# A change to a kernel

A Trainium2 kernel in raw Bass. Each change is traced through the code before it is run; then its result is given, and at the end why.

## The inputs

From the reference program:

~~~python
kernel_name = 'mk_flamingo_gated_d1_seqx_r4_2de49d'
~~~

The reference program's inputs, by name, type and shape:

~~~text
x: float32 [2, 1024, 256]
ctx_768: float32 [2, 64, 192]
mask_1x1xSxS2_bk0: bool [1, 1, 1024, 64]
g_xattn: float32 [1]
g_ffn: float32 [1]
L0_xattn_ln_gamma: float32 [256]
L0_xattn_ln_beta: float32 [256]
L0_xattn_Wq: float32 [256, 1024]
L0_xattn_Wkv: float32 [192, 2048]
L0_xattn_Wo: float32 [1024, 256]
L0_xattn_bo: float32 [256]
L0_ffn_gate_w: float32 [16, 256]
L0_ffn_w1: float32 [16, 256, 512]
L0_ffn_w2: float32 [16, 512, 256]
~~~

## The kernel

This version passes the check below. Parts that the changes do not touch are left out, as marked.

~~~python
from contextlib import ExitStack
import concourse.bass as bass
from concourse import mybir
F32 = mybir.dt.float32
F32R = mybir.dt.float32r
BF16 = mybir.dt.bfloat16
F16 = mybir.dt.float16
U32 = mybir.dt.uint32
I32 = mybir.dt.int32
U8 = mybir.dt.uint8
ALU = mybir.AluOpType
ACT = mybir.ActivationFunctionType
AX = mybir.AxisListType
P = 128
# ... lines 15 to 20 stand in the diff
HEADS, HDIM = 16, 64
INNER = HEADS * HDIM
HC = INNER // P
HK = HEADS * KEYS
HALF = HK // 2
EXPERTS, FF = 16, 512
FC = FF // P
CAPACITY = int(1.25 * TOKENS * 2 / EXPERTS)
SLOT_TILES = -(-CAPACITY // P)
SLOTS = [min(P, CAPACITY - P * j) for j in range(SLOT_TILES)]
ROW = DIM + 2
TOKEN, WEIGHT = DIM, DIM + 1
RING = 6
GATHERS = 5
DUMMY = SLOT_TILES * P
EPS = 1e-5
MASKED = 1e30
SCALE = HDIM ** -0.5
class Count:
    def __init__(self, engine, sem):
        self.engine, self.sem, self.k = engine, sem, 0
    def done(self, instruction):
        self.k += 1
        instruction.then_inc(self.sem, 1)
        self.engine.wait_ge(self.sem, self.k)
    def mark(self, instruction):
        self.k += 1
        instruction.then_inc(self.sem, 1)
    def sync(self):
        wait(self.engine, self.sem, self.k)
def exists(t, n=TILES):
    return 0 <= t < n
def wait(engine, sem, value):
    if value > 0:
        engine.wait_ge(sem, value)
def build(nc, x, ctx_in, mask, g_xattn, g_ffn, ln_gamma, ln_beta, wq, wkv, wo, bo, gate_w, w1, w2, out):
# ... lines 57 to 63 left out
    with ExitStack() as held:
        def sb(name, shape, dt=F32):
            return held.enter_context(nc.sbuf_tensor(name, shape, dt))
        def pb(name, shape, dt=F32):
            return held.enter_context(nc.psum_tensor(name, shape, dt))
        def sem(name):
            return held.enter_context(nc.semaphore(name))
# ... lines 71 to 80 left out
        score_t = sb("score_t", [P, 2 * DC * BATCH * HK], F32R)
# ... lines 82 to 85 left out
        ident = sb("ident", [P, P])
        ident_b = sb("ident_b", [P, P], BF16)
        before = sb("before", [P, P], BF16)
# ... lines 89 to 92 left out
        power = sb("power", [P, TILES])
# ... lines 94 to 97 left out
        tgates = sb("tgates", [P, 2])
# ... lines 99 to 110 left out
        x_all = sb("x_all", [P, TILES, DIM])
# ... lines 112 to 115 left out
        ln_c = sb("ln_c", [P, TILES])
        ln_d = sb("ln_d", [P, TILES])
        ln_r = sb("ln_r", [P, TILES])
        ln_nb = sb("ln_nb", [P, TILES])
# ... lines 120 to 137 stand in the diff
        gexp = sb("gexp", [P, 2, EXPERTS])
        gden = sb("gden", [P, 2, EXPERTS])
        prob = sb("prob", [P, 2, EXPERTS])
        prob0 = sb("prob0", [P, 2, EXPERTS])
# ... lines 142 to 146 left out
        both = sb("both", [P, 2, EXPERTS], BF16)
# ... lines 148 to 174 left out
        def x_hl(p, k):
            n, at = DC * CAPACITY, 4 * FC * CAPACITY
            return value_t[:, at + (2 * p + k) * n:at + (2 * p + k + 1) * n].rearrange("p (c s) -> p c s", c=DC)
        ps_scores = pb("ps_scores", [P, 4, 512])
        ps_pT = pb("ps_pT", [P, 2, 512])
        ps_out = pb("ps_out", [P, 512])
# ... lines 181 to 187 stand in the diff
            return bank.rearrange("p (a e) -> p a e", a=2)
        def h_at(t, h):
            if t == 0:
                return h_first[:, 2 * h:2 * h + 2]
# ... lines 192 to 196 left out
        ld_ctx, ld_wv, ld_wo = (sem(f"ld_{n}") for n in ("ctx", "wv", "wo"))
        ld_wk = [sem(f"ld_wk{n}") for n in range(2)]
        ld_wq = [sem(f"ld_wq{n}") for n in range(2)]
        ld_x = [sem(f"ld_x{n}") for n in range(3)]
        ld_gate, ld_small, ld_mask = (sem(f"ld_{n}") for n in ("gate", "small", "mask"))
        consts, diag0, idle_ready = sem("consts"), sem("diag0"), sem("idle_ready")
        gate_centred, rows_sent = sem("gate_centred"), sem("rows_sent")
        filled, out_act, out_dve = sem("filled"), sem("out_act"), sem("out_dve")
        gates_ready, mask_ready = sem("gates_ready"), sem("mask_ready")
        stats1_ready, ln1_ready = sem("stats1_ready"), sem("ln1_ready")
        z1_ready, z1_turned, xn_ready, xn_split = sem("z1_ready"), sem("z1_turned"), sem("xn_ready"), sem("xn_split")
        scored, centred, low_ready, exped0, exped1 = (sem(n) for n in ("scored", "centred", "low_ready", "exped0", "exped1"))
        norm_ready, normed = sem("norm_ready"), sem("normed")
# ... lines 210 to 216 stand in the diff
        dispatched = [sem(f"dispatched{k}") for k in range(2)]
        dve_done, routing_done, pool_done = sem("dve_done"), sem("routing_done"), sem("pool_done")
        w1_loaded = [sem(f"w1_loaded{k}") for k in range(2)]
        w2_loaded = [sem(f"w2_loaded{k}") for k in range(2)]
        w1_high, w1_low, w2_high, w2_low = (sem(n) for n in ("w1_high", "w1_low", "w2_high", "w2_low"))
        fetched = [sem(f"fetched{k}") for k in range(GATHERS)]
        added = [sem(f"added{k}") for k in range(2)]
        xg_turned, x_high, x_low = sem("xg_turned"), sem("x_high"), sem("x_low")
        h_made, h_act, h_high, h_low = sem("h_made"), sem("h_act"), sem("h_high"), sem("h_low")
        y_made, y_ready, y_lowered, y_last = sem("y_made"), sem("y_ready"), sem("y_lowered"), sem("y_last")
        JOBS = [("ctx", 0)] + [("kr", n) for n in range(2)]
        JOBS += [("kt", 0), ("gate", 0), ("kt", 1)] + [("q", n) for n in range(HC // 2)]
        JOBS += [("score", n) for n in range(4)] + [("vr", n) for n in range(2)]
        N_FIRST = len(JOBS)
        JOBS += [("score", n) for n in range(4, 6)] + [("vt", n) for n in range(2)] + [("score", n) for n in range(6, HC)]
        N_KEYS = len(JOBS)
        JOBS += [("value", n) for n in range(HC)]
# ... lines 234 to 248 stand in the diff
            jobs_after = jobs_after or JOBS_AFTER
            for s in range(-2, end):
                step(s, s % 2, s // 2)
                if job:
                    for n in jobs_after.get(s, ()):
                        job(n, *JOBS[n])
# ... lines 255 to 260 left out
        def _(sp):
# ... lines 262 to 289 left out
            def step(s, j, i):
# ... lines 291 to 301 left out
            def fetch(e):
                if exists(e, EXPERTS):
# ... lines 304 to 306 left out
                    at, r = e * TOKENS, e % GATHERS
# ... lines 308 to 326 left out
        def _(pool):
# ... lines 328 to 353 left out
            def first_norms(a, b):
# ... lines 355 to 365 left out
                pool.tensor_scalar(ln_nb[:, a:b], la, -1.0, None, ALU.mult).then_inc(ln1_ready, 1)
            first_norms(0, X_FIRST)
            def mark_tokens(r):
                if r >= RING // 2:
                    dispatch_done(pool, r - RING // 2)
                at = 2 * r % RING
                done.done(pool.tensor_tensor(z2[:, at:at + 2, :, TOKEN].bitcast(I32), token[:, 2 * r:2 * r + 2, None].to_broadcast([P, 2, 2]),
                                             zeros[:, 0:4].bitcast(I32).rearrange("p (k q) -> p k q", k=2), ALU.add))
            def dispatch(r, k, choices=(0, 1)):
                pool.wait_ge(z2_ready, 2 * r + k + 1)
                for q in choices:
                    pool.indirect_dma_start(padded, bass.IndirectOffsetOnAxis(ap=slot_row[:, r % 2, k, q:q + 1], axis=0),
                                            z2[:, (2 * r + k) % RING, q], None).then_inc(dispatched[r % 2], 16)
# ... lines 379 to 388 stand in the diff
                def split():
                    t, p = s + 1, (j + 1) % 2
                    if exists(t):
                        pool.wait_ge(xn_ready, t + 1)
                        wait(pool, scored, 2 * (t - 1))
# ... lines 394 to 443 stand in the diff
            pool.memset(sent[:, :], 0.0).then_inc(rows_sent, 1)
            for k in range(2):
                pool.wait_ge(x1_stored[k], 16 * TILES // 2)
            pool.wait_ge(spare_stored, 16)
            for e in range(EXPERTS):
                j, i, r = e % 2, e // 2, e % GATHERS
                pool.wait_ge(fetched[r], 48 * (e // GATHERS + 1))
                wait(pool, added[(j + 1) % 2], SLOT_TILES * 16 * (i + j))
                for k in range(SLOT_TILES):
# ... lines 453 to 456 left out
                    pool.indirect_dma_start(out, bass.IndirectOffsetOnAxis(ap=xg[0:SLOTS[k], r, k, TOKEN:TOKEN + 1].bitcast(U32), axis=0),
                                            y[0:SLOTS[k], j, k], None, compute_op=ALU.add).then_inc(added[j], 16)
# ... lines 459 to 461 left out
        def _(act):
# ... lines 463 to 465 left out
            def job(n, kind, a):
# ... lines 467 to 472 left out
                elif kind in ("kr", "vr"):
                    at = a * INNER // 2
                    op = act.activation(kv_rows[0:HDIM, 0 if kind == "kr" else 1, at:at + INNER // 2], bank[0:HDIM], ACT.Copy)
                elif kind in ("kt", "vt"):
# ... lines 477 to 481 left out
                    op = act.activation(to, bank[0:HDIM].rearrange("p (c b m) -> p c b m", c=4, b=BATCH), ACT.Copy,
                                        scale=-SCALE if kind == "kt" else 1.0)
# ... lines 484 to 493 left out
                op.then_inc(out_act, 1)
            for n in range(N_FIRST):
                job(n, *JOBS[n])
            def copy_probs(t):
# ... lines 498 to 513 stand in the diff
                act.activation(x1T[:, :, :].rearrange("p c n -> p (c n)"), ps_x1T, ACT.Copy).then_inc(x1T_ready, 1)
            def gate_exp(t):
                p = t % 2
                act.wait_ge(ln2_ready, t + 1)
# ... lines 518 to 536 stand in the diff
                    wait(act, xn_split, t)
                    for c in range(DC):
# ... lines 539 to 546 stand in the diff
                    for n, (a, _) in enumerate(NORMS):
                        if t == a:
# ... lines 549 to 572 stand in the diff
            act.wait_ge(gated, TILES)
            act.activation(act_scratch[:, :], minus[:, :], ACT.Gelu)
            def rows_high(t, j):
                if exists(t, EXPERTS):
                    act.wait_ge(xg_turned, t + 1)
                    act.activation(x_hl(j, 0), ps_pT[:, :, 0:CAPACITY], ACT.Copy).then_inc(x_high, 1)
            def expert(e, j, i):
# ... lines 580 to 596 left out
                def result(k):
                    if exists(e, EXPERTS):
                        act.wait_ge(y_made, SLOT_TILES * e + k + 1)
                        act.activation(y[0:SLOTS[k], j, k], y_tile(e, k)[0:SLOTS[k]], ACT.Copy,
                                       scale=xg[0:SLOTS[k], e % GATHERS, k, WEIGHT:WEIGHT + 1]).then_inc(y_ready, 1)
# ... lines 602 to 611 left out
                if exists(e, EXPERTS):
                    act.wait_ge(y_made, SLOT_TILES * (e + 1))
                    wait(act, y_last, e)
                    act.activation(y_low[:, :], y_tile(e, 2)[SLOTS[2]:], ACT.Copy,
                                   scale=xg[SLOTS[2]:, e % GATHERS, 2, WEIGHT:WEIGHT + 1]).then_inc(y_lowered, 1)
            expert_steps(expert)
        @block.vector
        def _(dve):
            done = Count(dve, dve_done)
            def job(n, kind, a):
# ... lines 622 to 629 left out
                elif kind in ("kr", "vr"):
                    at = a * INNER // 2
# ... lines 632 to 684 left out
            link = Count(dve, routing_done)
            def counts_of(r):
                dve.wait_ge(counted, r + 1)
                for k in range(2):
                    op = dve.tensor_tensor(rsel[:, k], chosen[:, k],
# ... lines 690 to 702 stand in the diff
                if route:
                    dve.wait_ge(gated_read, r * 2 + 2)
                if place:
                    dve.wait_ge(counts_read, r + 1)
# ... lines 707 to 725 stand in the diff
                    if r >= 2:
                        dispatch_done(dve, r - 2)
                    dve.scalar_tensor_tensor(slot_row[:, r % 2], top_i[:, :, 0:2], float(TOKENS), rank[:, :, :], ALU.mult, ALU.add
                                             ).then_inc(slots_ready, 1)
                    link.mark(dve.tensor_tensor(running[:, :], running[:, :], both[:, 1], ALU.add))
                if exists(t3):
                    dve.wait_ge(x1_ready, t3 + 1)
# ... lines 733 to 738 left out
                if exists(t3):
                    wait(dve, ln2_ready, t3 - 1)
                    dve.bn_aggr(mv2[:, p3], stats2[:, :]).then_inc(stats2_ready, 1)
# ... lines 742 to 744 left out
                if exists(t1):
                    done.sync()
                    dve.wait_ge(exped1, t1 + 1)
                    done.mark(dve.reciprocal(row_inv[:, :], row_sum[:, p1]))
                low(1)
                if route:
                    link.sync()
                    link.mark(dve.scalar_tensor_tensor(den[:, :, :], top[:, :, 0:1], 1e-6, top[:, :, 1:2], ALU.add, ALU.add))
                if exists(t1):
                    nan = nan_row[:, t1 % PER_BATCH:t1 % PER_BATCH + 1]
# ... lines 755 to 763 stand in the diff
                    link.sync()
                    link.mark(dve.tensor_tensor(chosen[:, :, :, :],
                                                iota_f[:, None, None, :].to_broadcast([P, 2, 2, EXPERTS]),
                                                top_i[:, :, 0:2, None].to_broadcast([P, 2, 2, EXPERTS]),
# ... lines 768 to 770 left out
                if exists(t):
                    src = [ps_scores[:, h].rearrange("p (n k) -> p n k", k=KEYS) for h in range(2)]
                    dve.wait_ge(scored, 2 * t + 1)
                    done.mark(dve.tensor_reduce(row_low[:, 0:8], src[0], AX.X, ALU.min))
                if route:
                    link.sync()
                    with nc.allow_low_precision(reason="counts of 0, 1 and 2 are exact"):
                        dve.tensor_reduce(both[:, :, :], chosen[:, :, :, :].rearrange("p k q e -> p k e q"), AX.X, ALU.add
# ... lines 779 to 786 stand in the diff
                    dve.tensor_reduce(row_low[:, 8:HEADS], src[1], AX.X, ALU.min).then_inc(low_ready, 1)
                if route:
                    at = 2 * r % RING
# ... lines 790 to 796 stand in the diff
                    link.mark(dve.reciprocal(prob0[:, :, :], gden[:, :, :]))
                if begin:
                    link.sync()
                    dve.tensor_scalar(prob[:, :, :], prob0[:, :, :], -1.0, None, ALU.max).then_inc(gated_read, 2)
                if route:
                    counts_of(r)
                if 0 <= s <= 1:
                    if s == 0:
                        dve.wait_ge(ld_x[2], 16)
                    stats(TILES // 2 + 4 * s, TILES // 2 + 4 * s + 4)
# ... lines 807 to 827 stand in the diff
                link.done(dve.reciprocal(prob0[:, a:b, :], gden[:, a:b, :]))
                dve.tensor_scalar(prob[:, a:b, :], prob0[:, a:b, :], -1.0, None, ALU.max).then_inc(gated_read, b - a)
                dve.wait_ge(gated_read, 2 * r + b)
                for k in range(a, b):
                    link.mark(dve.max(top[:, k], prob[:, k]))
            def find(a, b):
                link.sync()
                for k in range(a, b):
                    link.mark(dve.max_index(top_i[:, k], top[:, k], prob[:, k]))
            def choose(r, a, b):
                n = b - a
                link.done(dve.tensor_tensor(chosen[:, a:b, :, :], iota_f[:, None, None, :].to_broadcast([P, n, 2, EXPERTS]),
                                            top_i[:, a:b, 0:2, None].to_broadcast([P, n, 2, EXPERTS]), ALU.is_equal))
# ... lines 841 to 846 stand in the diff
                link.mark(dve.scalar_tensor_tensor(z2[:, at + a:at + b, :, WEIGHT], top[:, a:b, 0:2], tgates[:, 1:2],
                                                   rden[:, a:b, :].to_broadcast([P, n, 2]), ALU.mult, ALU.mult))
            def place(r, a, b, n):
                dve.wait_ge(counts_read, n)
                link.done(dve.tensor_reduce(rank[:, a:b, :], rsel[:, a:b, :, :], AX.X, ALU.add))
                dispatch_done(dve, r - 2)
                dve.scalar_tensor_tensor(slot_row[:, r % 2, a:b], top_i[:, a:b, 0:2], float(TOKENS), rank[:, a:b, :], ALU.mult, ALU.add
                                         ).then_inc(slots_ready, 1)
                for k in range(a, b):
                    link.done(dve.tensor_tensor(running[:, :], running[:, :], both[:, k], ALU.add))
            def counts_of_one(k):
                dve.wait_ge(counted, PAIRS + k)
# ... lines 859 to 899 stand in the diff
                if exists(t, EXPERTS):
                    dve.wait_ge(x_high, t + 1)
                    dve.tensor_tensor(x_hl(j, 1), ps_pT[:, :, 0:CAPACITY], x_hl(j, 0).bitcast(F32), ALU.subtract).then_inc(x_low, 1)
            def expert(e, j, i):
# ... lines 904 to 907 left out
                if exists(t, EXPERTS):
                    for h in range(2):
                        fs, n = slice(2 * h, 2 * h + 2), 2 * P
                        dve.wait_ge(h_act, 2 * t + h + 1)
                        wait(dve, y_made, SLOT_TILES * (t - 1))
# ... lines 913 to 939 left out
        def _(pe):
            def job(n, kind, a):
# ... lines 942 to 955 left out
                elif kind in ("kr", "vr"):
# ... lines 957 to 962 left out
                    at = (INNER if kind == "vr" else 0) + a * INNER // 2
                    pe.matmul(bank, ctxT[:, 0], wkv_a[:, at:at + INNER // 2], start=True, stop=False)
                    op = pe.matmul(bank, ctxT[0:CTX - P, 1], wkv_b[:, at:at + INNER // 2], start=False, stop=True)
                elif kind in ("kt", "vt"):
# ... lines 967 to 969 left out
                    for q in range(4):
                        at = (4 * a + q) * P
                        op = pe.transpose(bank[:, q * P:(q + 1) * P], kv_rows[:, 0 if kind == "kt" else 1, at:at + P], ident[:, :])
                elif kind == "q":
                    if a % 2 == 0:
                        pe.wait_ge(ld_wq[a // 2], 16)
                    for q in range(2):
                        for c in range(DC):
                            at = (2 * a + q) * P
# ... lines 979 to 1003 left out
            def keep_busy(n):
                for _ in range(n):
                    pe.matmul(ps_misc[:, :], idle_rows[:, 0:P], idle_rows, start=True, stop=True)
# ... lines 1007 to 1012 left out
            PARTS = ((0, 0), (1, 0), (0, 1))
            def batch_of(t):
                return t // PER_BATCH
            def turn_probs(t):
                if t == 0:
                    pe.wait_ge(out_act, N_JOBS)
                    pe.wait_ge(out_dve, N_JOBS)
                    pe.wait_ge(consts, CONSTS)
                pe.wait_ge(normed, t + 1)
                for h in range(2):
                    wait(pe, p_low, 2 * (t - 1) + h + 1)
# ... lines 1024 to 1030 stand in the diff
                    pe.wait_ge(out_act, N_KEYS)
                    pe.wait_ge(out_dve, N_KEYS)
                    pe.wait_ge(mask_ready, 1)
                if h == 0:
                    pe.wait_ge(xn_split, t + 1)
                    wait(pe, centred, t)
                else:
                    wait(pe, exped1, t)
# ... lines 1039 to 1042 left out
                for c in range(DC):
                    for a, b in PARTS:
                        last = c == DC - 1 and (a, b) == PARTS[-1]
                        mv = score_w[b][:, c, batch_of(t), HALF * h:HALF * (h + 1)]
                        op = pe.matmul(dst, xn[:, t % 2, a, c], mv, start=False, stop=last)
                op.then_inc(scored, 1)
            def turn_x1(t):
                pe.wait_ge(x1_ready, t + 1)
                wait(pe, x1T_ready, t)
                for c in range(DC):
                    op = pe.transpose(ps_x1T[:, c * P:(c + 1) * P], x1[:, t % 2, c * P:(c + 1) * P], ident[:, :])
                op.then_inc(x1_turned, 1)
            def router(t):
                pe.wait_ge(x1T_ready, t + 1)
                wait(pe, gated, t)
                for c in range(DC):
# ... lines 1059 to 1065 stand in the diff
                    if c in between:
# ... lines 1067 to 1073 stand in the diff
                if r >= LATE_PAIR:
                    pe.wait_ge(centred, TILES)
                    wait(pe, counts_read, r)
                else:
                    wait(pe, gated, 2 * r + 3)
                pe.wait_ge(chosen_ready, r + 1)
                to = count_bank(r)
                for k in range(2):
                    pe.matmul(to[:, k], ones_b[:, :], running[:, :], start=True, stop=False)
                    if k == 1:
                        pe.matmul(to[:, k], ones_b[:, :], both[:, 0], start=False, stop=False)
                    op = pe.matmul(to[:, k], before[:, :], both[:, k], start=False, stop=True)
                op.then_inc(counted, 1)
            def count_one(k):
                wait(pe, counts_read, PAIRS - 1 + k)
                pe.wait_ge(chosen_ready, PAIRS + k)
                to = count_bank(PAIRS - 1)
# ... lines 1091 to 1116 stand in the diff
                    wait(pe, xn_ready, t)
# ... lines 1118 to 1136 stand in the diff
                if exists(t, EXPERTS):
                    wait(pe, x_low, t)
                    pe.wait_ge(fetched[t % GATHERS], 48 * (t // GATHERS + 1))
                    for k in range(SLOT_TILES):
# ... lines 1141 to 1161 left out
            def second_product(e, j, i):
                if exists(e, EXPERTS):
# ... lines 1164 to 1177 left out
                    at = P * (SLOT_TILES - 1)
# ... lines 1179 to 1216 left out
~~~

## The check

Each version is built for the chip and then run in the instruction-level simulator with its race detector on. The run must end, and the outputs must be finite and agree with the reference within bounds. A version can fail by a data race, a semaphore race, a deadlock, NaN or inf, wrong values, a read of memory that it has not written, or a refusal by the build. The simulator fills memory that was never written with NaN and refuses most reads of bytes that still belong to an earlier tile.

## Change 1, to the kernel above

~~~diff
--- before.py
+++ after.py
@@ -15,6 +15,8 @@
 BATCH, SEQ, DIM = 2, 1024, 256
 TOKENS = BATCH * SEQ
 TILES = TOKENS // P
+LAST = TILES - 1
+DEEP = 3
 PER_BATCH = SEQ // P
 DC = DIM // P
 KEYS, CTX = 64, 192
@@ -120,18 +122,20 @@
         z1 = sb("z1", [P, DIM])
         xn_full = sb("xn_full", [P, DC, P])
         xn = sb("xn", [P, 2, 2, DC, P], F32R)
-        probs = sb("probs", [P, 2, HEADS, KEYS])
+        probs = sb("probs", [P, DEEP, HEADS, KEYS])
         row_low = sb("row_low", [P, HEADS])
         row_sum = sb("row_sum", [P, 2, HEADS])
         row_inv = sb("row_inv", [P, HEADS])
         norm = sb("norm", [P, 2, HEADS])
         pT = sb("pT", [P, 2, HC, P], F32R)
-        kv_rows = probs[:, :, :, :].rearrange("p a n k -> p a (n k)")
+        pT_late = score_t[:, 6 * 1024:].rearrange("p (k c n) -> p k c n", k=2, c=HC)
+        kv_rows = probs[:, 0:2].rearrange("p a n k -> p a (n k)")
         idle_rows = zeros[:, :].bitcast(BF16)
         x1 = sb("x1", [P, 2, DIM])
         stats2 = sb("stats2", [P, 6])
         mv2 = sb("mv2", [P, 2, 2])
         l2 = sb("l2", [P, 2, 3])
+        shift = sb("shift", [P, 2, 1])
         eps_c = sb("eps_c", [P, 1])
         z2 = sb("z2", [P, RING, 2, ROW])
         x1T = wq_sb[:, 0, 0:DC * P].rearrange("p (c n) -> p c n", c=DC)
@@ -181,7 +185,10 @@
         ps_misc = pb("ps_misc", [P, 512])
         ps_x1T = ps_scores[:, 3, 0:DIM]
         ps_zT = ps_misc[:, 0:DIM]
-        ps_attn = ps_out[:, 0:DIM]
+        def attn_of(t):
+            return ps_out[:, t % 2 * DIM:(t % 2 + 1) * DIM]
+        def pT_of(t, k):
+            return pT_late[:, k] if t in (LAST - 2, LAST) else pT[:, k]
         ps_logits = ps_scores[:, 2, 0:32].rearrange("p (a e) -> p a e", a=2)
         def count_bank(r):
             bank = ps_scores[:, 0, 0:32] if r >= LATE_PAIR else ps_scores[:, 2, 32:64]
@@ -210,7 +217,7 @@
         turned, p_high, p_low, attended = sem("turned"), sem("p_high"), sem("p_low"), sem("attended")
         x1_ready, stats2_ready, ln2_ready = (sem(n) for n in ("x1_ready", "stats2_ready", "ln2_ready"))
         z2_ready, x1_turned, x1T_ready, logits, gated = (sem(n) for n in ("z2_ready", "x1_turned", "x1T_ready", "logits", "gated"))
-        gated_read = sem("gated_read")
+        gated_read, shifted = sem("gated_read"), sem("shifted")
         x1_stored = [sem(f"x1_stored{k}") for k in range(2)]
         chosen_ready, counted, counts_read, slots_ready = (sem(n) for n in ("chosen_ready", "counted", "counts_read", "slots_ready"))
         spare_stored, empty_ready, empty_stored = sem("spare_stored"), sem("empty_ready"), sem("empty_stored")
@@ -234,15 +241,16 @@
         N_JOBS = len(JOBS)
         JOB_OF = {job: n for n, job in enumerate(JOBS)}
         BANKS = [ps_scores[:, n] for n in range(4)], [ps_pT[:, 0], ps_pT[:, 1], ps_out[:, :], ps_scores[:, 3]]
-        JOBS_AFTER = {-2: range(N_FIRST, N_FIRST + 4), -1: range(N_FIRST + 4, N_KEYS + 4), 0: range(N_KEYS + 4, N_JOBS)}
+        VALUES_AFTER = {0: range(N_KEYS + 3, N_KEYS + 5), 1: range(N_KEYS + 5, N_JOBS)}
+        JOBS_AFTER = {-2: range(N_FIRST, N_FIRST + 4), -1: range(N_FIRST + 4, N_KEYS + 3)}
         X_FIRST = 2
         NORMS = ((0, X_FIRST), (X_FIRST, TILES // 2), (TILES // 2, TILES - 4), (TILES - 4, TILES))
         def bank_of(n):
             return BANKS[0][n % 4] if n < N_KEYS else BANKS[1][(n - N_KEYS) % 4]
         SPLIT_W2 = {-2: (0, 1), -1: ()}
         PAIRS = TILES // 2
-        LAST = TILES - 1
         LATE_PAIR = PAIRS - 3
+        LATE_TILE = 2 * LATE_PAIR + 2
         CONSTS = 7
         block = held.enter_context(nc.Block())
         def steps(step, job=None, jobs_after=None, end=TILES):
@@ -379,10 +387,18 @@
             def second_norm(t):
                 p = t % 2
                 pool.wait_ge(stats2_ready, t + 1)
+                if t >= LATE_TILE:
+                    pool.tensor_tensor(l2[:, p, 1:2], l2[:, p, 0:1], power[:, 0:1], ALU.pow).then_inc(ln2_ready, 1)
+                    return
                 wait(pool, z2_ready, t - 1)
                 done.done(pool.tensor_tensor(l2[:, p, 0:1], mv2[:, p, 1:2], eps_c[:, :], ALU.add))
                 done.done(pool.tensor_tensor(l2[:, p, 1:2], l2[:, p, 0:1], power[:, 0:1], ALU.pow))
                 pool.tensor_scalar(l2[:, p, 2:3], mv2[:, p, 0:1], l2[:, p, 1:2], -1.0, ALU.mult, ALU.mult).then_inc(ln2_ready, 1)
+            def normalise(t):
+                p = t % DEEP
+                pool.wait_ge(norm_ready, t + 1)
+                pool.tensor_tensor(probs[:, p], probs[:, p], norm[:, t % 2, :, None].to_broadcast([P, HEADS, KEYS]),
+                                   ALU.mult).then_inc(normed, 1)
             def step(s, j, i):
                 if s == 0:
                     first_norms(*NORMS[1])
@@ -394,50 +410,46 @@
                         done.done(pool.tensor_copy(xn[:, p, 0], xn_full[:, :, :]))
                         pool.tensor_tensor(xn[:, p, 1], xn_full[:, :, :], xn[:, p, 0].bitcast(F32),
                                            ALU.subtract).then_inc(xn_split, 1)
-                def normalise():
-                    t, p = s - 1, (j + 1) % 2
-                    if exists(t):
-                        pool.wait_ge(norm_ready, t + 1)
-                        pool.tensor_tensor(probs[:, p], probs[:, p], norm[:, p, :, None].to_broadcast([P, HEADS, KEYS]),
-                                           ALU.mult).then_inc(normed, 1)
+                u, ju, iu = s - 1, (j + 1) % 2, (s - 1) // 2
                 if 1 <= s <= 2:
-                    normalise()
+                    normalise(s - 1)
                     split()
                 else:
                     split()
-                    if exists(s - 3) and s < LAST:
-                        second_norm(s - 3)
-                    normalise()
-                    if s == LAST:
-                        second_norm(s - 3)
+                    if exists(u - 3):
+                        second_norm(u - 3)
+                    if exists(s - 1):
+                        normalise(s - 1)
                 if s == 1:
                     first_norms(*NORMS[2])
                 if s == 4:
                     first_norms(*NORMS[3])
-                r = i - 3
-                if exists(r, PAIRS) and s < LAST:
-                    if j == 0:
+                r = iu - 3
+                if exists(r, PAIRS):
+                    if ju == 0:
                         mark_tokens(r)
                         pool.wait_ge(slots_ready, r + 1)
                         if r == 0:
                             pool.wait_ge(empty_stored, 16 * SLOT_TILES)
-                    dispatch(r, j)
-                    if s == LAST - 1:
+                    dispatch(r, ju)
+                    if s == LAST:
                         dispatch(r, 1)
             steps(step)
             mark_tokens(PAIRS - 3)
+            normalise(LAST)
+            mark_tokens(PAIRS - 2)
             pool.wait_ge(slots_ready, PAIRS - 2)
-            dispatch(PAIRS - 3, 0, (0,))
+            dispatch(PAIRS - 3, 0)
+            second_norm(LAST - 3)
+            dispatch(PAIRS - 3, 1, (0,))
             second_norm(LAST - 2)
-            dispatch(PAIRS - 3, 0, (1,))
-            dispatch(PAIRS - 3, 1)
-            mark_tokens(PAIRS - 2)
+            dispatch(PAIRS - 3, 1, (1,))
             mark_tokens(PAIRS - 1)
             second_norm(LAST - 1)
             pool.wait_ge(slots_ready, PAIRS - 1)
             dispatch(PAIRS - 2, 0)
+            second_norm(LAST)
             dispatch(PAIRS - 2, 1)
-            second_norm(LAST)
             for k in range(2):
                 pool.wait_ge(slots_ready, PAIRS + k)
                 dispatch(PAIRS - 1, k)
@@ -498,16 +510,23 @@
                 for h in range(2):
                     act.wait_ge(turned, 2 * t + h + 1)
                     if h == 0:
-                        wait(act, attended, t)
-                    act.activation(pT[:, 0, 4 * h:4 * h + 4].rearrange("p c n -> p (c n)"), ps_pT[:, h],
+                        wait(act, attended, t if t < LAST - 2 else t - 1)
+                    if t == LAST - 2:
+                        act.wait_ge(scored, 2 * TILES)
+                    act.activation(pT_of(t, 0)[:, 4 * h:4 * h + 4].rearrange("p c n -> p (c n)"), ps_pT[:, h],
                                    ACT.Copy).then_inc(p_high, 1)
             def second_rows(t):
                 p = t % 2
                 act.wait_ge(ln2_ready, t + 1)
+                bias = l2[:, p, 2:3]
+                if t >= LATE_TILE:
+                    bias = shift[:, p]
+                    act.activation(bias, l2[:, p, 2:3], ACT.Copy, scale=l2[:, p, 1:2]).then_inc(shifted, 1)
+                    act.wait_ge(shifted, t - LATE_TILE + 1)
                 if t >= RING:
                     dispatch_done(act, (t - RING) // 2)
                 act.activation(z2[:, t % RING, :, 0:DIM], x1[:, p, None, :].to_broadcast([P, 2, DIM]), ACT.Identity,
-                               bias=l2[:, p, 2:3], scale=l2[:, p, 1:2]).then_inc(z2_ready, 1)
+                               bias=bias, scale=l2[:, p, 1:2]).then_inc(z2_ready, 1)
             def copy_x1(t):
                 act.wait_ge(x1_turned, t + 1)
                 wait(act, logits, t)
@@ -518,19 +537,21 @@
                 act.wait_ge(logits, t + 1)
                 wait(act, gated_read, t - 1)
                 act.activation(gexp[:, p], ps_logits[:, p], ACT.Exp, scale=l2[:, p, 1:2]).then_inc(gated, 1)
-            def probs_exp(t):
-                j = t % 2
+            def first_exp(t):
                 act.wait_ge(centred, t + 1)
-                act.activation(probs[:, j, 0:8], probs[:, j, 0:8], ACT.Exp, scale=-1.0).then_inc(exped0, 1)
+                act.activation(probs[:, t % DEEP, 0:8], probs[:, t % DEEP, 0:8], ACT.Exp, scale=-1.0).then_inc(exped0, 1)
                 act.wait_ge(low_ready, t + 1)
-                for n in range(8, HEADS):
+            def later_exp(t, a, b):
+                for n in range(a, b):
                     at = (n - 8) * KEYS
-                    op = act.activation(probs[:, j, n], ps_scores[:, 1, at:at + KEYS], ACT.Exp, scale=-1.0,
-                                        bias=row_low[:, n:n + 1], accum_out=row_sum[:, j, n:n + 1])
-                op.then_inc(exped1, 1)
+                    op = act.activation(probs[:, t % DEEP, n], ps_scores[:, 1, at:at + KEYS], ACT.Exp, scale=-1.0,
+                                        bias=row_low[:, n:n + 1], accum_out=row_sum[:, t % 2, n:n + 1])
+                if b == HEADS:
+                    op.then_inc(exped1, 1)
             def step(s, j, i):
-                if exists(s - 2):
-                    copy_probs(s - 2)
+                u = s - 1
+                if exists(u - 2):
+                    copy_probs(u - 2)
                 t = s + 1
                 if exists(t):
                     act.wait_ge(z1_turned, t + 1)
@@ -539,8 +560,8 @@
                         op = act.activation(xn_full[:, c], ps_zT[:, c * P:(c + 1) * P], ACT.Identity,
                                             bias=beta[:, c:c + 1], scale=gamma[:, c:c + 1])
                     op.then_inc(xn_ready, 1)
-                if exists(s - 4):
-                    second_rows(s - 4)
+                if exists(u - 4):
+                    second_rows(u - 4)
                 t = s + 2
                 if exists(t):
                     wait(act, z1_turned, t)
@@ -549,24 +570,31 @@
                             act.wait_ge(ln1_ready, n + 1)
                     act.activation(z1[:, :], x_all[:, t], ACT.Identity,
                                    bias=ln_nb[:, t:t + 1], scale=ln_r[:, t:t + 1]).then_inc(z1_ready, 1)
-                if exists(s - 3):
-                    copy_x1(s - 3)
-                if exists(s - 3) and s < LAST:
-                    gate_exp(s - 3)
+                if exists(u - 3):
+                    copy_x1(u - 3)
+                if exists(u - 3) and s < LAST:
+                    gate_exp(u - 3)
                 if exists(s):
-                    probs_exp(s)
-                if s == LAST:
-                    gate_exp(s - 3)
-            steps(step, job=job, jobs_after={-2: range(N_FIRST, N_FIRST + 2), -1: range(N_FIRST + 2, N_KEYS + 4), 0: JOBS_AFTER[0]})
+                    first_exp(s)
+                if exists(s) and s < LAST:
+                    later_exp(s, 8, HEADS)
+            steps(step, job=job, jobs_after={-2: range(N_FIRST, N_FIRST + 2), -1: range(N_FIRST + 2, N_KEYS + 3), **VALUES_AFTER})
+            copy_probs(LAST - 2)
+            later_exp(LAST, 8, 12)
+            gate_exp(LAST - 4)
+            later_exp(LAST, 12, HEADS)
+            second_rows(LAST - 4)
             copy_probs(LAST - 1)
+            copy_x1(LAST - 3)
+            gate_exp(LAST - 3)
+            copy_probs(LAST)
+            second_rows(LAST - 3)
             copy_x1(LAST - 2)
-            second_rows(LAST - 3)
             gate_exp(LAST - 2)
             second_rows(LAST - 2)
-            copy_probs(LAST)
             copy_x1(LAST - 1)
+            gate_exp(LAST - 1)
             second_rows(LAST - 1)
-            gate_exp(LAST - 1)
             copy_x1(LAST)
             gate_exp(LAST)
             second_rows(LAST)
@@ -690,13 +718,14 @@
                                            count_bank(r)[:, k, None, :].to_broadcast([P, 2, EXPERTS]), ALU.mult)
                 op.then_inc(counts_read, 1)
             def step(s, j, i):
-                r = i - 2 if j == 1 else i - 3
-                route = j == 1 and exists(r, PAIRS)
-                place = j == 0 and exists(r, PAIRS)
-                begin = j == 0 and exists(i - 2, PAIRS)
+                u, ju, iu = s - 1, (j + 1) % 2, (s - 1) // 2
+                r = iu - 2 if ju == 1 else iu - 3
+                route = ju == 1 and exists(r, PAIRS)
+                place = ju == 0 and exists(r, PAIRS)
+                begin = ju == 0 and exists(iu - 2, PAIRS) and s < LAST
                 def low(h):
-                    if exists(s - 2):
-                        dve.wait_ge(p_high, 2 * (s - 2) + h + 1)
+                    if exists(u - 2):
+                        dve.wait_ge(p_high, 2 * (u - 2) + h + 1)
                         dve.tensor_tensor(pT[:, 1, 4 * h:4 * h + 4].rearrange("p c n -> p (c n)"), ps_pT[:, h],
                                           pT[:, 0, 4 * h:4 * h + 4].rearrange("p c n -> p (c n)").bitcast(F32),
                                           ALU.subtract).then_inc(p_low, 1)
@@ -707,19 +736,19 @@
                 t1, p1 = s - 1, (j + 1) % 2
                 if exists(t1):
                     dve.wait_ge(exped0, t1 + 1)
-                    done.mark(dve.tensor_reduce(row_sum[:, p1, 0:8], probs[:, p1, 0:8], AX.X, ALU.add))
+                    done.mark(dve.tensor_reduce(row_sum[:, p1, 0:8], probs[:, t1 % DEEP, 0:8], AX.X, ALU.add))
                 if route:
                     for k in range(2):
                         link.mark(dve.max(top[:, k], prob[:, k]))
                 if place:
                     link.mark(dve.tensor_reduce(rank[:, :, :], rsel[:, :, :, :], AX.X, ALU.add))
                     link.mark(dve.tensor_tensor(running[:, :], running[:, :], both[:, 0], ALU.add))
-                t3, p3 = s - 3, (j + 1) % 2
+                t3, p3 = u - 3, j
                 if exists(t3):
                     dve.wait_ge(attended, t3 + 1)
-                    wait(dve, x1_stored[p3], 16 * (i - 2 + j))
+                    wait(dve, x1_stored[p3], 16 * (iu - 2 + ju))
                     wait(dve, z2_ready, t3 - 1)
-                    dve.scalar_tensor_tensor(x1[:, p3], ps_attn, tgates[:, 0:1], x_all[:, t3], ALU.mult, ALU.add
+                    dve.scalar_tensor_tensor(x1[:, p3], attn_of(t3), tgates[:, 0:1], x_all[:, t3], ALU.mult, ALU.add
                                              ).then_inc(x1_ready, 1)
                 if place:
                     link.sync()
@@ -755,9 +784,8 @@
                     done.sync()
                     wait(dve, normed, t1 - 1)
                     dve.tensor_scalar(norm[:, p1], row_inv[:, :], nan, None, ALU.add).then_inc(norm_ready, 1)
-                if s == 1:
-                    for n in JOBS_AFTER[0]:
-                        job(n, *JOBS[n])
+                for n in VALUES_AFTER.get(s - 1, ()):
+                    job(n, *JOBS[n])
                 if place:
                     link.sync()
                 if route:
@@ -779,8 +807,8 @@
                                           ).then_inc(chosen_ready, 1)
                 if exists(t):
                     done.sync()
-                    wait(dve, turned, 2 * (t - 1))
-                    dve.tensor_tensor(probs[:, j, 0:8], src[0], row_low[:, 0:8, None].to_broadcast([P, 8, KEYS]),
+                    wait(dve, turned, 2 * (t - DEEP + 1))
+                    dve.tensor_tensor(probs[:, t % DEEP, 0:8], src[0], row_low[:, 0:8, None].to_broadcast([P, 8, KEYS]),
                                       ALU.subtract).then_inc(centred, 1)
                 if exists(t):
                     dve.wait_ge(scored, 2 * t + 2)
@@ -790,7 +818,7 @@
                     link.mark(dve.scalar_tensor_tensor(z2[:, at:at + 2, :, WEIGHT], top[:, :, 0:2], tgates[:, 1:2],
                                                        rden[:, :, :].to_broadcast([P, 2, 2]), ALU.mult, ALU.mult))
                 if begin:
-                    dve.wait_ge(gated, s - 2)
+                    dve.wait_ge(gated, u - 2)
                     link.mark(dve.tensor_scalar(gden[:, :, :], gexp[:, :, :], 1.0, None, ALU.add))
                 if begin:
                     link.sync()
@@ -807,21 +835,24 @@
             steps(step, job=job, jobs_after={-1: JOBS_AFTER[-1]})
             def low_probs(t, h):
                 dve.wait_ge(p_high, 2 * t + h + 1)
-                dve.tensor_tensor(pT[:, 1, 4 * h:4 * h + 4].rearrange("p c n -> p (c n)"), ps_pT[:, h],
-                                  pT[:, 0, 4 * h:4 * h + 4].rearrange("p c n -> p (c n)").bitcast(F32),
+                dve.tensor_tensor(pT_of(t, 1)[:, 4 * h:4 * h + 4].rearrange("p c n -> p (c n)"), ps_pT[:, h],
+                                  pT_of(t, 0)[:, 4 * h:4 * h + 4].rearrange("p c n -> p (c n)").bitcast(F32),
                                   ALU.subtract).then_inc(p_low, 1)
             def first_residual(t):
                 p = t % 2
                 dve.wait_ge(attended, t + 1)
                 dve.wait_ge(x1_stored[p], 16 * (t // 2))
                 dve.wait_ge(z2_ready, t - 1)
-                dve.scalar_tensor_tensor(x1[:, p], ps_attn, tgates[:, 0:1], x_all[:, t], ALU.mult, ALU.add).then_inc(x1_ready, 1)
+                dve.scalar_tensor_tensor(x1[:, p], attn_of(t), tgates[:, 0:1], x_all[:, t], ALU.mult, ALU.add).then_inc(x1_ready, 1)
                 dve.wait_ge(x1_ready, t + 1)
                 done.mark(dve.bn_stats(stats2[:, :], x1[:, p]))
             def second_stats(t):
+                p = t % 2
                 done.sync()
-                dve.wait_ge(ln2_ready, t - 1)
-                dve.bn_aggr(mv2[:, t % 2], stats2[:, :]).then_inc(stats2_ready, 1)
+                dve.wait_ge(z2_ready, t - 1)
+                done.done(dve.bn_aggr(mv2[:, p], stats2[:, :]))
+                dve.tensor_scalar(l2[:, p, 2:3], mv2[:, p, 0:1], -1.0, None, ALU.mult)
+                dve.tensor_scalar(l2[:, p, 0:1], mv2[:, p, 1:2], EPS, None, ALU.add).then_inc(stats2_ready, 1)
             def begin(r, a, b):
                 dve.wait_ge(gated, 2 * r + b)
                 link.done(dve.tensor_scalar(gden[:, a:b, :], gexp[:, a:b, :], 1.0, None, ALU.add))
@@ -841,6 +872,8 @@
                 with nc.allow_low_precision(reason="counts of 0, 1 and 2 are exact"):
                     dve.tensor_reduce(both[:, a:b, :], chosen[:, a:b, :, :].rearrange("p k q e -> p k e q"), AX.X, ALU.add
                                       ).then_inc(chosen_ready, 1)
+            def weigh(r, a, b):
+                n = b - a
                 link.done(dve.scalar_tensor_tensor(den[:, a:b, :], top[:, a:b, 0:1], 1e-6, top[:, a:b, 1:2], ALU.add, ALU.add))
                 link.done(dve.reciprocal(rden[:, a:b, :], den[:, a:b, :]))
                 at = 2 * r % RING
@@ -859,41 +892,53 @@
                 dve.tensor_tensor(rsel[:, k], chosen[:, k], count_bank(PAIRS - 1)[:, k, None, :].to_broadcast([P, 2, EXPERTS]), ALU.mult
                                   ).then_inc(counts_read, 1)
             t, p = LAST, LAST % 2
+            low_probs(LAST - 2, 0)
+            low_probs(LAST - 2, 1)
             dve.wait_ge(exped0, TILES)
-            done.mark(dve.tensor_reduce(row_sum[:, p, 0:8], probs[:, p, 0:8], AX.X, ALU.add))
-            place(PAIRS - 3, 0, 2, PAIRS - 2)
-            first_residual(LAST - 2)
-            second_stats(LAST - 2)
+            done.done(dve.tensor_reduce(row_sum[:, p, 0:8], probs[:, t % DEEP, 0:8], AX.X, ALU.add))
+            begin(PAIRS - 3, 0, 2)
+            find(0, 2)
             dve.wait_ge(exped1, TILES)
             done.done(dve.reciprocal(row_inv[:, :], row_sum[:, p]))
             nan = nan_row[:, t % PER_BATCH:t % PER_BATCH + 1]
             dve.wait_ge(normed, t - 1)
-            done.done(dve.tensor_scalar(norm[:, p], row_inv[:, :], nan, None, ALU.add))
+            dve.tensor_scalar(norm[:, p], row_inv[:, :], nan, None, ALU.add).then_inc(norm_ready, 1)
+            first_residual(LAST - 3)
+            link.sync()
+            choose(PAIRS - 3, 0, 2)
             low_probs(LAST - 1, 0)
             low_probs(LAST - 1, 1)
-            dve.tensor_tensor(probs[:, p], probs[:, p], norm[:, p, :, None].to_broadcast([P, HEADS, KEYS]), ALU.mult).then_inc(normed, 1)
+            weigh(PAIRS - 3, 0, 2)
+            counts_of(PAIRS - 3)
+            place(PAIRS - 3, 0, 2, PAIRS - 2)
+            second_stats(LAST - 3)
+            first_residual(LAST - 2)
+            second_stats(LAST - 2)
+            low_probs(LAST, 0)
+            low_probs(LAST, 1)
+            first_residual(LAST - 1)
             begin(PAIRS - 2, 0, 2)
             find(0, 2)
+            second_stats(LAST - 1)
             link.sync()
             choose(PAIRS - 2, 0, 2)
-            first_residual(LAST - 1)
-            second_stats(LAST - 1)
-            low_probs(LAST, 0)
+            weigh(PAIRS - 2, 0, 2)
             counts_of(PAIRS - 2)
             place(PAIRS - 2, 0, 2, PAIRS - 1)
-            low_probs(LAST, 1)
+            first_residual(LAST)
+            second_stats(LAST)
             begin(PAIRS - 1, 0, 1)
-            first_residual(LAST)
             find(0, 1)
-            second_stats(LAST)
             link.sync()
             choose(PAIRS - 1, 0, 1)
+            weigh(PAIRS - 1, 0, 1)
             counts_of_one(0)
             place(PAIRS - 1, 0, 1, PAIRS)
             begin(PAIRS - 1, 1, 2)
             find(1, 2)
             link.sync()
             choose(PAIRS - 1, 1, 2)
+            weigh(PAIRS - 1, 1, 2)
             counts_of_one(1)
             place(PAIRS - 1, 1, 2, PAIRS + 1)
             def rows_low(t, j):
@@ -1024,7 +1069,7 @@
                     for c in range(4):
                         k = 8 * h + 2 * c
                         op = pe.transpose(ps_pT[:, h, c * P:(c + 1) * P],
-                                          probs[:, t % 2, k:k + 2].rearrange("p n k -> p (n k)"), ident[:, :])
+                                          probs[:, t % DEEP, k:k + 2].rearrange("p n k -> p (n k)"), ident[:, :])
                     op.then_inc(turned, 1)
             def score(t, h):
                 if t == 0:
@@ -1059,7 +1104,7 @@
                     op = pe.matmul(ps_logits[:, t % 2], x1T[:, c], gateT[c], start=c == 0, stop=c == DC - 1)
                 op.then_inc(logits, 1)
             def attend(t, between):
-                wait(pe, x1_ready, t)
+                wait(pe, x1_ready, t - 1)
                 for c in range(HC):
                     if c % 4 == 0:
                         pe.wait_ge(p_low, 2 * t + c // 4 + 1)
@@ -1067,7 +1112,7 @@
                         between[c]()
                     for a, b in PARTS:
                         mv = value_w[b][:, batch_of(t), c]
-                        op = pe.matmul(ps_attn, pT[:, a, c], mv, start=c == 0 and (a, b) == PARTS[0],
+                        op = pe.matmul(attn_of(t), pT_of(t, a)[:, c], mv, start=c == 0 and (a, b) == PARTS[0],
                                        stop=c == HC - 1 and (a, b) == PARTS[-1])
                 op.then_inc(attended, 1)
             def counts(r):
@@ -1091,26 +1136,22 @@
                 pe.matmul(to[:, k], ones_b[:, :], running[:, :], start=True, stop=False)
                 pe.matmul(to[:, k], before[:, :], both[:, k], start=False, stop=True).then_inc(counted, 1)
             def step(s, j, i):
-                if exists(s - 2):
-                    turn_probs(s - 2)
-                if j == 0:
-                    wait(pe, counts_read, i - 2)
+                u, ju, iu = s - 1, (j + 1) % 2, (s - 1) // 2
+                if exists(u - 2):
+                    turn_probs(u - 2)
+                if ju == 0:
+                    wait(pe, counts_read, iu - 2)
                 if exists(s):
                     score(s, 0)
                     score(s, 1)
-                if exists(s - 3):
-                    turn_x1(s - 3)
-                r = i - 2
-                counted_here = j == 1 and exists(r, PAIRS)
-                between = {}
-                if exists(s - 3):
-                    between[HC // 2] = lambda: router(s - 3)
-                if counted_here and r >= LATE_PAIR:
-                    between[HC - 2] = lambda: counts(r)
-                if exists(s - 2):
-                    attend(s - 2, between)
-                if counted_here and r < LATE_PAIR:
-                    counts(r)
+                if exists(u - 3):
+                    turn_x1(u - 3)
+                if s == LAST:
+                    turn_probs(LAST - 2)
+                if exists(u - 2):
+                    attend(u - 2, {HC // 2: lambda: router(u - 3)} if exists(u - 3) else {})
+                if ju == 1 and exists(iu - 2, PAIRS):
+                    counts(iu - 2)
                 t = s + 2
                 if exists(t):
                     pe.wait_ge(z1_ready, t + 1)
@@ -1118,19 +1159,16 @@
                     for c in range(DC):
                         op = pe.transpose(ps_zT[:, c * P:(c + 1) * P], z1[:, c * P:(c + 1) * P], ident[:, :])
                     op.then_inc(z1_turned, 1)
-            steps(step, job=job, jobs_after={-2: range(N_FIRST + 2, N_KEYS), -1: range(N_KEYS, N_KEYS + 4), 0: JOBS_AFTER[0]})
+            steps(step, job=job, jobs_after={-2: range(N_FIRST + 2, N_KEYS), -1: range(N_KEYS, N_KEYS + 3), **VALUES_AFTER})
             turn_probs(LAST - 1)
-            turn_x1(LAST - 2)
-            keep_busy(5)
-            attend(LAST - 1, {HC // 2: lambda: router(LAST - 2)})
+            attend(LAST - 2, {1: lambda: turn_x1(LAST - 3), HC - 3: lambda: router(LAST - 3), HC - 1: lambda: counts(PAIRS - 3)})
             turn_probs(LAST)
+            attend(LAST - 1, {2: lambda: turn_x1(LAST - 2), HC - 2: lambda: router(LAST - 2)})
+            attend(LAST, {2: lambda: turn_x1(LAST - 1), HC - 2: lambda: router(LAST - 1)})
             counts(PAIRS - 2)
-            turn_x1(LAST - 1)
-            keep_busy(3)
-            attend(LAST, {HC // 2: lambda: router(LAST - 1)})
             turn_x1(LAST)
+            router(LAST)
             count_one(0)
-            router(LAST)
             count_one(1)
             def turn(e, j, i):
                 t = e + 2
~~~

### Trace

1. Hunks in order.
- Constants: LAST=15 and DEEP=3.
- Buffers: probs gets 3 slots. pT_late is a view of score_t from element 6144. shift is new, [P,2,1]. kv_rows is probs[:,0:2].
- PSUM: ps_attn becomes attn_of(t), one half of ps_out. pT_of picks the late view for tiles 13 and 15.
- Semaphore shifted is new.
- Value jobs are split 3/2/3. LATE_TILE=12.
- Pool: second_norm has a late form, normalise covers LAST, and dispatches move a step later.
- Scalar engine: copy_probs, second_rows, the exps and the tail are reordered.
- Vector engine: routing and residual use u=s-1. second_stats writes l2. The tail is reordered.
- PE: turn_probs and attend run a step later, attend waits x1_ready t-1, and the tail is reordered.

2. pT_late. score_t holds 2*2*2*1024 = 8192 elements, and from 6144 there remain 2048 = 2*8*128, which fits. Can the copy overwrite score weights still being read? copy_probs(13) has `act.wait_ge(scored, 2 * TILES)`, which is 32, so score(15,1) has finished. The vector write to k=1 follows p_high of the same tile. For reuse, tile 13 waits attended 13; tile 14 also waits 13, and pT's last reader was tile 12, which that covers. Tile 15 waits attended 14, past tile 13. Closed.

3. probs in three slots. The vector write of tile t waits turned 2*(t-2), so tile t-3 has been transposed. At t=3 it waits turned 2, which is tile 0 complete. At t=15 it waits 26, which is tile 12 complete; turn_probs(12) is issued at step 15 before score(15), so there is no cycle. The kv_rows readers are jobs below N_KEYS=22, and score(0) waits for both output semaphores at 22. Growth is 4096 bytes per partition plus the small shift; the total cannot be formed from the printed lines.

4. Value jobs. PE runs 22..24 after step -1, 25 and 26 after step 0, and 27..29 after step 1. The scalar engine matches. The vector engine does 25 and 26 in step 1 and 27..29 in step 2. Job 25 uses ps_scores bank 3, whose last earlier job is 19, released before score(0). turn_probs(0), at step 3, waits for all 30. ps_x1T is first written at step 4. The operands of the value job are in left-out lines; nothing printed shows a clash.

5. attn_of in the main loop. ps_out is [P,512] fp32, which is 2048 bytes, exactly one bank. Tile t uses columns 0..255 or 256..511 of that same bank. By bytes, x1_ready t-1 frees tile t's half. But the Trainium skill's PSUM page says a TensorE write and a VectorE read of one bank and quadrant at once collide even on disjoint columns. Can attend(t) write while the vector engine reads tile t-1? In step s the vector engine reads tile s-4 and then executes `dve.wait_ge(x1_ready, t3 + 1)`. No low(0) appears in the printed lines up to that wait, and low(1) stands after it, so low(0) falls in an elided part after the wait. attend(s-3) waits p_low 2*(s-3)+1 before its first matmul, and low(0) posts that only after the residual is done. In the loop the bank is ordered, by p_low rather than by x1_ready.

6. The same bank in the tail. Vector order is: `low_probs(LAST - 2, 0)`, `low_probs(LAST - 2, 1)`, routing, norm, then `first_residual(LAST - 3)`. So p_low reaches 27 and 28 before the read of attn_of(12). PE finishes attend(12) at step 15 (attended 13), runs turn_probs(14), then attend(13). Its entry is `wait(pe, x1_ready, t - 1)`, which is 12, met by tile 11's residual, and then p_low 27. It then issues three matmuls for c=0 into columns 256..511. Only at c=1 does `turn_x1(LAST - 3)` wait x1_ready 13. first_residual(12) needs attended 13, x1_stored and z2_ready 11. None of these waits for the c=0 matmuls of tile 13, and those matmuls do not wait for the residual.

7. Does turn_probs(14), issued before attend(13), order it some other way? It waits normed 15 and p_low 27 and 28. normed 15 comes from Pool's normalise(14), which hangs on norm_ready 15, posted in vector step 15, before first_residual(12). The p_low values also precede it. So no path runs from the residual read of tile 12 to the first matmuls of tile 13.

8. Next pair. attend(14) waits x1_ready 13 and p_low 29, and writes c=0 and c=1 before `turn_x1(LAST - 2)` at c=2. low_probs(14,0) and low_probs(14,1) stand before first_residual(13) in vector order, and first_residual(13) starts once attended 14 is there. turn_probs(15) before attend(14) needs normed 16, and norm_ready 16 is posted ahead of first_residual(12). Again six matmuls in the bank are unordered with a read of its other half. For attend(15), low_probs(15,0) is likewise before first_residual(14), so the third pair is open too.

9. Is bank-level ordering kept elsewhere? router waits gated t although ps_logits has two slots, and counts waits gated 2r+3 before writing beside the logits. These guard a bank, not bytes. The tail of ps_out has no such guard.

10. shift and l2. second_stats waits z2_ready t-1, so second_rows(t-2), and gate_exp before it, have finished with that slot. Both vector l2 writes precede stats2_ready on an in-order engine, and Pool's pow posts ln2_ready. The scalar engine writes shift and waits shifted 1..4 for tiles 12..15. The new operands are [P,1] SBUF pointers and legal.

11. Tail deadlock check. copy_probs(15) needs attended 14. attend(13) contains counts(5), needing chosen_ready 6; choose(5) precedes low_probs(14), and begin(5) needs gated 12 from gate_exp(11). second_stats(13) needs z2_ready 12 from second_rows(12-1). first_residual(14) needs 13 from second_rows(12), issued after copy_probs(15). Pool's dispatch(5,0) needs slots_ready 6 before second_norm(12), and place(5) precedes second_stats(12). No cycle appears.

12. Weighing. The late aliasing, the three-slot ring and the tail waits close. The half-bank accumulators do not: in the tail the low half of the next tile's probabilities is released before the previous residual is read, so PE writes ps_out while VectorE may read it. The forecast is an unordered PSUM bank access, first between attend(13) and first_residual(12).

Verdict before the run: it fails with a data race (chance of passing: 22 in 100).

### Result

The version failed with a data race.

~~~text
PsumBankConflict: PSUM bank conflict (core 0): DVE READ(ps_out) and the earlier PE WRITE(ps_out) both use PSUM bank 6, partitions 0-31, and nothing orders them: the earlier instruction is PE instruction #851 and engine DVE is only synchronized with PE instructions through #840.
Prior Instruction I-4217 :  PE Matmult out=[dt.float32@ps_out_set+256:[[512, 128], [1, 256]]] in=[dt.float32r@value_t_set+6144:[[8192, 128], [1, 256]], dt.float32r@score_t_set+6144:[[8192, 128], [1, 128]]] start_tensor_calc=False stop_tensor_calc=False tile_size=(128, 128) tile_position=(0, 0) 
Current Instruction I-2540 : DVE TensorScalarPtr wait:S[z2_ready]>=11 out=[dt.float32@x1_set:[[512, 128], [1, 256]]] in=[dt.float32@ps_out_set:[[512, 128], [1, 256]], dt.float32@tgates_set:[[2, 128], [1, 1]], dt.float32@x_all_set+3072:[[4096, 128], [1, 256]]] op0=AluOpType.mult reverse0=False op1=AluOpType.add reverse1=False apply_transpose=False is_tensor_scalar_addr=False is_scalar_tensor_tensor=True is_tensor_tensor_scan=False negate_second_output=False  update:S[x1_ready]++1
~~~

## Trying a fix

Step 6 found it: PE #851 is a tile 13 `c=0` matmul into ps_out+256; the DVE read is `first_residual(12)`. The lowered `wait(pe, x1_ready, t - 1)` set it off. Waiting for t at entry covers all three tail pairs from steps 6 and 8.

~~~diff
--- before.py
+++ after.py
@@ -1105,5 +1105,5 @@
                 op.then_inc(logits, 1)
             def attend(t, between):
-                wait(pe, x1_ready, t - 1)
+                wait(pe, x1_ready, t)
                 for c in range(HC):
                     if c % 4 == 0:
~~~

Count t means that the residual of tile t-1 has read ps_out before tile t's first matmul. No cycle appears: `turn_x1` already demands that count inside attend(13), attend(14) and attend(15), and before attend in the loop; the residual needs only the earlier attend and z2_ready 11, 12 or 13. Half-bank storage remains. Left-out uses of score_t and a fault hidden later in the tail are the remaining risks. Chance of passing: 77 in 100.

The patched version passed the check.

The passing run confirms the order and shows no further fault; the patched version was not run on a chip. The patch cures the fault, giving up the tail's overlap of a tile's first three or six matmuls with the previous residual; the halves now gain no overlap. "needs only the earlier attend and z2_ready" is false: `dve.wait_ge(x1_stored[p], 16 * (t // 2))` and earlier DVE work also gate that residual.

## Why change 1 failed

The Trainium skill's PSUM page decides it: a TensorE write and a VectorE read in one bank and quadrant at the same time collide even at disjoint columns; the run then ends with status 1004, and the read mostly returns wrong data. Before the change every tile used one region, and `wait(pe, x1_ready, t)` put each tile's first matmul after the previous residual. On hardware the result can be wrong if the two overlap in time (not run).

The trace in hindsight. Step 6 decided it, and the message names exactly its pair. Step 2 is false where it says "tile 13 waits attended 13": `wait(act, attended, t if t < LAST - 2 else t - 1)` with t=13 gives 12. The slip is harmless, since tile 13 writes `pT_late`. Step 5 is false where it says that the loop is ordered "by p_low rather than by x1_ready": PE runs `turn_x1(u - 3)` before `attend(u - 2, ...)`, and its `pe.wait_ge(x1_ready, t + 1)` already waits for the previous residual. So the order in the loop does not rest on where the left-out lines place low(0). Step 3 could not form the space total; the simulator run settles that the build accepted it. Step 8's two later pairs also follow from the code, but the message does not show them; the wait in the patched version orders both. The patched version also runs to the end with the tail waits of step 11.

To carry over. When a change splits one PSUM bank between successive tiles and loosens the wait on the previous reader, check that each write by TensorE and each other engine's access to the other half in the same quadrants are ordered, one way or the other, in the tail as well as the loop, because the Trainium skill counts collisions by bank and quadrant.
